# A change to a kernel

A Trainium2 kernel in raw Bass. Each change is traced through the code before it is run; then its result is given, and at the end why.

## The inputs

The reference program's inputs, by name, type and shape:

~~~text
x: float32 [100000, 48]
src: int32 [25000]
dst: int32 [25000]
edge_attr_40: float32 [25000, 40]
edge_weight: float32 [25000]
node_type_119: int32 [100000]
node_vec: float32 [100000]
L0_gnn_W1: float32 [48, 40]
L0_gnn_b1: float32 [48]
L0_gnn_W2: float32 [48, 48]
L0_gnn_b2: float32 [48]
L0_gnn_emb: float32 [119, 32]
L0_gnn_adaptW: float32 [32, 32]
L0_gnn_gamma: float32 [48]
L0_gnn_beta: float32 [48]
~~~

## The kernel

This version passes the check below. Parts that the changes do not touch are left out, as marked.

~~~python
from contextlib import ExitStack
import concourse.bass as bass
from concourse import mybir
ALU = mybir.AluOpType
ACT = mybir.ActivationFunctionType
BF16 = mybir.dt.bfloat16
F32 = mybir.dt.float32
I32 = mybir.dt.int32
AX_X = mybir.AxisListType.X
P = 128
N = 100000
H = 48
E = 25000
R_ATTR = 40
NZ = 119
G = 32
CUTOFF = 6.0
EPS = 1e-5
TOT_MIN = 1e-8
C = 4
EC = C * P
A = 2
B = C // A
NCH = -(-E // EC)
EPAD = NCH * EC
NT = NCH * C
RING = 4
PEEL = RING + 1
assert (NCH - PEEL) % RING == 0
W = H + 2
S = H + 1
TRASH = N
LOADS = 11
PAD_ROW = N + 2 * P
SUM_J = 784
SUM_ROWS = P * SUM_J
CLEAR_J = 28
CLEAR_REP = 4
assert SUM_ROWS > PAD_ROW and SUM_J % (CLEAR_J * CLEAR_REP) == 0
ZK = 4
ZR = ZK * P
ZW = -(-N // ZR)
NJ = N // P
REST = N - NJ * P
XJ = NJ + 1
CJ = 17
CA = 10
TRING = 4
NST = XJ // CJ
TPEEL = 6
assert (NST - TPEEL) % TRING == 0
ARENA = 11520
BK = 65
assert NST * CJ == XJ
XLOOP = (NCH - PEEL) * CJ
SET_PHASE = 10
SET_VTS = 39
SET_TOTAL = 45
TRAIL = 7
OA, OB, OC = 2, 9, 12
SPLIT = ((0, CA), (CA, CJ))
LAST = 6
def gnn_resnorm(nc, x, table, src_row, cols, src_col, weight, attr, z_rows, z_before, w1, b1, w2, emb_t, adapt_t,
                gamma, beta, out):
    sums = nc.dram_tensor("sums", (SUM_ROWS, S), F32, kind="Internal").ap()
    ctx = ExitStack()
    with ctx:
        def sb(name, shape, dt):
            return ctx.enter_context(nc.sbuf_tensor(name, shape, dt))
        def sem(name):
            return ctx.enter_context(nc.semaphore(name))
        def bank(name):
            return ctx.enter_context(nc.psum_tensor(name, [P, 512], F32))
# ... lines 74 to 76 left out
        def carve(n, dt=F32, parts=P):
            size = n if dt != BF16 else -(-n // 2)
            at[0] += size
            assert at[0] <= ARENA
            a = arena[0:parts, at[0] - size:at[0]]
            return (a if dt == F32 else a.bitcast(dt))[:, 0:n]
        def carve3(j, k, dt=F32, parts=P):
            return carve(j * k, dt, parts).rearrange("p (j k) -> p j k", k=k)
        row = [carve(EC, I32) for _ in range(2)]
        att = [carve(B * P, parts=A * R_ATTR) for _ in range(2)]
        hid = carve(B * P, parts=A * H + 1)
        clear = carve(CLEAR_J * S)
        over = at[0]
        mask = [carve(2 * 3 * P) for _ in range(2)]
# ... lines 91 to 99 left out
        onehot = carve(EC, BF16)
        gated = carve3(C, H)
# ... lines 102 to 106 left out
        col = [carve(C, I32) for _ in range(RING)]
        tg = [carve3(C, W) for _ in range(RING)]
        idx = [carve(C, I32) for _ in range(RING)]
        zb = carve(C, BF16)
        msg = carve3(C, H)
        rhs = carve3(C, S)
        agg = [carve3(C, S) for _ in range(2)]
        wj_a, wb_a = carve(C), carve(C)
        cnt, moved, adapt, z2 = carve(C), carve(C), carve(C), carve(C)
        picked = carve3(C, NZ, BF16)
        found = carve3(C, ZW, BF16)
        msum = carve3(C, 1)
        xsum = carve3(2 * CJ, 1)
        srci = carve(NT, I32)
        srcf, trash, cw, zcol = carve(NT), carve(NT), carve(NT), carve(NT)
        zdiff = carve3(ZK, ZW, BF16)
        tri = carve(2 * P)
        ident = carve(P, BF16)
# ... lines 125 to 127 left out
        types = carve(NZ)
        nodes = carve(ZW)
        w1s = carve(A * H, parts=A * R_ATTR)
        b1s = carve(1, parts=A * H)
        w2s = carve(A * H, parts=A * H + 1)
        embs, vts = carve(NZ, parts=G), carve(NZ, parts=G)
        adps = carve(G, parts=G)
        pair = [carve(NZ, BF16, parts=NZ) for _ in range(3)]
# ... lines 136 to 159 left out
        ps = [ctx.enter_context(nc.psum_tensor(f"ps{n}", [P, 2, 512], F32)) for n in range(4)]
        p_type, p_hid = ps[0][:, 0, :], ps[0][:, 1, :]
        p_gate, p_pair = ps[1][:, 0, :], ps[1][:, 1, :]
# ... lines 163 to 167 left out
        s_xp = [sem(f"s_xp{r}") for r in range(RING)]
        s_clear = sem("s_clear")
        s_zero = sem("s_zero")
        s_col = [sem(f"s_col{r}") for r in range(RING)]
        s_row = [sem(f"s_row{q}") for q in range(2)]
        s_tg = [sem(f"s_tg{r}") for r in range(RING)]
# ... lines 174 to 180 left out
        s_pair0 = sem("s_pair0")
        s_sin = sem("s_sin")
        s_ab = sem("s_ab")
        s_apart = sem("s_apart")
        s_look = sem("s_look")
        s_found = sem("s_found")
        s_zb = sem("s_zb")
        s_bc = sem("s_bc")
        s_oh = sem("s_oh")
        s_aa = sem("s_aa")
        s_ad = sem("s_ad")
        s_g1 = sem("s_g1")
        s_si = sem("s_si")
        s_g2 = sem("s_g2")
        s_wj = sem("s_wj")
        s_wb = sem("s_wb")
        s_gp = sem("s_gp")
        s_mask = sem("s_mask")
        s_moved = sem("s_moved")
        s_idx = sem("s_idx")
        s_m1 = sem("s_m1")
        s_m2 = sem("s_m2")
        s_msg = sem("s_msg")
        s_ag = sem("s_ag")
        s_ev = sem("s_ev")
        s_xs = sem("s_xs")
# ... lines 207 to 212 left out
        block = ctx.enter_context(nc.Block())
        def chunks(eng, body, start=PEEL, end=NCH):
            for c in range(start):
                body(c, c)
            assert start >= PEEL - 1 and (end - start) % RING == 0
            with eng.Fori(0, (end - start) // RING) as i:
                for k in range(RING):
                    body(i * RING + (start + k), start + k)
        def nth(c, first, ring, each):
            if isinstance(c, int):
                return (c // ring + 1) * each
            return (c - first % ring) * (each // ring) + each
        def row_z(q, a, b):
            n = int(a >= CA)
            return p_z[q][:, n, (a - n * CA) * H:(b - n * CA) * H].rearrange("p (j k) -> p j k", k=H)
        def turns(eng, body):
            for n in range(TPEEL):
                body(n, n, lambda lag, n=n: n >= lag)
            with eng.Fori(0, (NST - TPEEL) // TRING) as i:
                for k in range(TRING):
                    body(i * TRING + (TPEEL + k), TPEEL + k, lambda lag: True)
            for n in range(NST, NST + LAST):
                body(n, n, lambda lag, n=n: n - lag < NST)
        @block.sync
        def _(sp):
            x_v = x[0:NJ * P, :].rearrange("(p j) c -> p j c", p=P)
            for r in range(TRING):
                sp.sem_inc(s_out[r], 16)
            def load(c, f):
                r, q = f % RING, f % 2
                if f >= RING:
                    sp.wait_ge(s_msg, c - (RING - 1))
                if f == PEEL - 1:
                    sp.wait_ge(s_xpad, 1)
                    sp.dma_start(xc[:, XLOOP:NJ, :], x_v[:, XLOOP:NJ, :]).then_inc(s_x, 16)
                    sp.dma_start(xc[0:REST, NJ, :], x[NJ * P:N, :]).then_inc(s_x, 16)
                if f >= PEEL:
                    lo = (c - PEEL) * CJ
                    sp.dma_start(xc[:, bass.ds(lo, CJ), :], x_v[:, bass.ds(lo, CJ), :]).then_inc(s_xp[f % RING], 16)
                sp.dma_start(col[r][:, :], cols[bass.ds(c, 1)].rearrange("a p k -> (a p) k")).then_inc(s_col[r], 16)
                if f >= 2:
                    sp.wait_ge(s_mask, c - 1)
                    sp.wait_ge(s_g1, c - 1)
                sp.dma_start(row[q][:, :], src_row[bass.ds(c, 1), :].partition_broadcast(P).rearrange("p a k -> p (a k)")).then_inc(s_row[q], 16)
                sp.dma_start(att[q], attr[bass.ds(c, 1)].rearrange("a r k -> (a r) k")).then_inc(s_row[q], 16)
            chunks(sp, load)
            sums_v = sums[0:NJ * P, :].rearrange("(p j) c -> p j c", p=P)
            out_v = out[0:NJ * P, :].rearrange("(p j) c -> p j c", p=P)
            sp.wait_ge(s_sc, NCH * 64)
            sp.wait_ge(s_gp, NCH)
            sp.wait_ge(s_ag, NCH)
            def fetch(k, f):
                q = f % TRING
                if f >= TRING:
                    sp.wait_ge(s_t, k - (TRING - 1))
                for a, b in ((0, CJ // 2), (CJ // 2, CJ)):
                    sp.dma_start(agg_t[q][:, a:b, :], sums_v[:, bass.ds(k * CJ + a, b - a), :]).then_inc(s_agg[q], 16)
            def store(k, f):
                sp.wait_ge(s_o, k + 1)
                sp.wait_ge(s_op, k + 1)
                sp.dma_start(out_v[:, bass.ds(k * CJ, CJ), :], z_t[f % TRING]).then_inc(s_out[f % TRING], 16)
            first = TRAIL + 2
            for k in range(first):
# ... lines 276 to 284 left out
            q = last % TRING
            sp.wait_ge(s_t, last - (TRING - 1))
            sp.dma_start(agg_t[q][:, 0:CJ - 1, :], sums_v[:, last * CJ:NJ, :]).then_inc(s_agg[q], 16)
            sp.dma_start(agg_t[q][0:REST, CJ - 1, :], sums[NJ * P:N, :]).then_inc(s_agg[q], 16)
            for k in range(last - TRAIL, last):
                store(k, k)
            sp.wait_ge(s_o, NST)
            sp.wait_ge(s_op, NST)
            sp.dma_start(out_v[:, last * CJ:NJ, :], z_t[q][:, 0:CJ - 1, :]).then_inc(s_out[q], 16)
            sp.dma_start(out[NJ * P:N, :], z_t[q][0:REST, CJ - 1, :]).then_inc(s_out[q], 16)
            for r in range(TRING):
                sp.wait_ge(s_out[r], 16 * (1 + len(range(r, NST, TRING)) + (r == q)))
        @block.gpsimd
        def _(pool):
            nc.gpsimd.memset(clear, 0.0).then_inc(s_clear, 1)
            nc.gpsimd.memset(tri[:, :], 1.0).then_inc(s_cst, 1)
            nc.gpsimd.memset(ident[:, :], 0.0).then_inc(s_cst, 1)
            nc.gpsimd.iota(lane[:, :], [[0, 1]], base=0, channel_multiplier=-1,
                           allow_small_or_imprecise_dtypes=True).then_inc(s_cst, 1)
            nc.gpsimd.iota(types[:, :], [[1, NZ]], base=0, channel_multiplier=0,
                           allow_small_or_imprecise_dtypes=True).then_inc(s_cst, 1)
            nc.gpsimd.iota(trash[:, :].rearrange("p (g b) -> p g b", b=2), [[0, NT // 2], [P, 2]], base=TRASH,
                           channel_multiplier=1, allow_small_or_imprecise_dtypes=True).then_inc(s_cst, 1)
            nc.gpsimd.iota(nodes[:, :], [[1, ZW]], base=0, channel_multiplier=0,
                           allow_small_or_imprecise_dtypes=True).then_inc(s_cst, 1)
            nc.gpsimd.iota(edge[:, :], [[-P * ZW, ZK]], base=0, channel_multiplier=-ZW,
                           allow_small_or_imprecise_dtypes=True).then_inc(s_cst, 1)
            nc.gpsimd.memset(flip[:, :], -1.0).then_inc(s_cst, 1)
            nc.gpsimd.memset(identf[:, :], 0.0).then_inc(s_cst, 1)
            nc.gpsimd.memset(mean_w[:, :], 0.0).then_inc(s_cst, 1)
            nc.gpsimd.memset(ones[:, :], 1.0).then_inc(s_cst, 1)
            pool.wait_ge(s_cst, 11)
            nc.gpsimd.affine_select(out=identf[:, :], in_=identf[:, :], compare_op=ALU.not_equal, fill=1.0,
                                    base=0, pattern=[[-1, P]], channel_multiplier=1).then_inc(s_cst, 1)
            nc.gpsimd.affine_select(out=mean_w[:, :], in_=mean_w[:, :], compare_op=ALU.not_equal, fill=-1.0 / H,
                                    base=0, pattern=[[-1, P]], channel_multiplier=1).then_inc(s_cst, 1)
            nc.gpsimd.affine_select(out=flip[:, :], in_=flip[:, :], compare_op=ALU.not_equal, fill=1.0,
                                    base=0, pattern=[[P, ZK]], channel_multiplier=1).then_inc(s_cst, 1)
            nc.gpsimd.affine_select(out=tri[:, P:2 * P], in_=tri[:, P:2 * P], compare_op=ALU.is_ge, fill=0.0,
                                    base=0, pattern=[[-1, P]], channel_multiplier=1).then_inc(s_cst, 1)
            nc.gpsimd.affine_select(out=ident[:, :], in_=ident[:, :], compare_op=ALU.not_equal, fill=1.0,
                                    base=0, pattern=[[-1, P]], channel_multiplier=1).then_inc(s_cst, 1)
            def gather(c, f, ts):
                r = f % RING
                if 0 in ts:
                    pool.wait_ge(s_col[r], nth(c, f, RING, 16))
                    if f >= RING:
                        pool.wait_ge(s_msg, c - (RING - 1))
                pool.sem_inc(s_pool, 1)
                for t in ts:
                    pool.indirect_dma_start(tg[r][:, t, :], None, table, bass.IndirectOffsetOnAxis(
                        ap=col[r][:, t:t + 1], axis=0)).then_inc(s_tg[r], 16)
            def scatter(c, f, g):
                r, q = f % RING, f % 2
# ... lines 339 to 346 left out
                for t in (2 * g, 2 * g + 1):
                    pool.indirect_dma_start(sums, bass.IndirectOffsetOnAxis(ap=idx[r][:, t:t + 1], axis=0),
                                            agg[q][:, t, :], None, compute_op=ALU.add).then_inc(s_sc, 16)
            LAG = 3
            def turn(c, f):
                gather(c, f, (0, 1))
                if f >= LAG:
                    scatter(c - LAG, f - LAG, 0)
                gather(c, f, (2, 3))
                if f >= LAG:
                    scatter(c - LAG, f - LAG, 1)
# ... lines 358 to 361 left out
            def turn_t(n, f, on):
                if on(3):
                    k, q, h = n - 3, (f - 3) % TRING, (f - 3) % 2
                    pool.wait_ge(s_r1, k + 1)
                    nc.gpsimd.tensor_tensor(y_t[q], y_t[q], rs1[h][:, :, :].broadcast_to([P, CJ, H]), ALU.mult).then_inc(s_u, 1)
                if on(1):
                    k, q, h = n - 1, (f - 1) % TRING, (f - 1) % 2
# ... lines 369 to 372 left out
                    nc.gpsimd.tensor_tensor(y_t[q], agg_t[q][:, :, 0:H], rt[h][:, :, :].broadcast_to([P, CJ, H]),
                                            ALU.mult).then_inc(s_t, 1)
                if on(3):
                    k, q = n - 3, (f - 3) % TRING
                    pool.wait_ge(s_u, k + 1)
                    nc.gpsimd.tensor_tensor(y_t[q], y_t[q], gam[:, :, :].broadcast_to([P, CJ, H]), ALU.mult).then_inc(s_v, 1)
            turns(pool, turn_t)
        @block.scalar
        def _(act):
            big = CLEAR_J * CLEAR_REP
            zeros = clear.rearrange("p (a k) -> p a k", a=1).broadcast_to([P, CLEAR_REP, CLEAR_J * S])
            def zero(n):
                act.dma_start(sums.rearrange("(p j) c -> p (j c)", p=P)[:, n * big * S:(n + 1) * big * S].rearrange(
                    "p (a k) -> p a k", a=CLEAR_REP), zeros).then_inc(s_zero, 16)
            act.dma_start(srci[:, :], src_col).then_inc(s_w, 16)
            act.dma_start(wt[:, :], weight).then_inc(s_w, 16)
            act.dma_start(embs[:, :], emb_t).then_inc(s_w, 16)
            act.dma_start(adps[:, :], adapt_t).then_inc(s_w, 16)
            act.wait_ge(s_clear, 1)
# ... lines 392 to 394 left out
            act.dma_start(w1s[:, :], w1).then_inc(s_w, 16)
            act.dma_start(b1s[:, :], b1).then_inc(s_w, 16)
            act.dma_start(w2s[:, :], w2).then_inc(s_w, 16)
            act.dma_start(gam[:, 0, :], gamma.partition_broadcast(P).rearrange("p a k -> p (a k)")).then_inc(s_w, 16)
            act.dma_start(bet[:, 0, :], beta.partition_broadcast(P).rearrange("p a k -> p (a k)")).then_inc(s_w, 16)
            for n in range(1, SUM_J // big):
                zero(n)
# ... lines 402 to 404 left out
            act.wait_ge(s_set, SET_TOTAL)
            def compare(c, f, ks):
                if 0 in ks:
                    act.wait_ge(s_row[f % 2], nth(c, f, 2, 32))
                    if f >= 1:
                        act.wait_ge(s_look, 2 * c)
                for k in ks:
                    last = nc.scalar.activation(above[:, k, :], row[f % 2], ACT.Sign, bias=edge[:, k:k + 1])
                if ZK - 1 in ks:
                    last.then_inc(s_ab, 1)
            def layer(c, f):
                act.wait_ge(s_g1, c + 1)
                if f >= 1:
                    act.wait_ge(s_g2, c)
                nc.scalar.activation(hid[0:A * H, :], p_hid[0:A * H, 0:B * P], ACT.Silu, bias=b1s).then_inc(s_si, 1)
            def turn(c, f, more=True):
                act.wait_ge(s_bc, c + 1)
                nc.scalar.activation(apart, p_type[:, 0:EC], ACT.Abs, bias=lane).then_inc(s_apart, 1)
                act.wait_ge(s_apart, c + 1)
                if f >= 1:
                    act.wait_ge(s_aa, c)
                nc.scalar.activation(onehot, apart, ACT.Relu, scale=-1.0, bias=1.0).then_inc(s_oh, 1)
                if more:
                    compare(c + 1, f + 1, (0,))
                if f >= 1:
                    evacuate(c - 1, f - 1)
                if more:
                    compare(c + 1, f + 1, (1, 2, 3))
                    layer(c + 1, f + 1)
                act.wait_ge(s_g2, c + 1)
                act.wait_ge(s_wb, c + 1)
                if f >= 1:
                    act.wait_ge(s_m1, c)
                for t in range(C):
                    last = nc.scalar.activation(gated[:, t, :], p_gate[:, t * H:(t + 1) * H], ACT.Identity,
                                                scale=wj_a[:, t:t + 1], bias=wb_a[:, t:t + 1])
                last.then_inc(s_gp, 1)
            def evacuate(c, f):
                act.wait_ge(s_ag, c + 1)
                if f >= 2:
                    act.wait_ge(s_sc, (c - 1) * 64)
                nc.scalar.activation(agg[f % 2], p_agg[:, 0:C * S].rearrange("p (t k) -> p t k", k=S),
                                     ACT.Copy).then_inc(s_ev, 1)
            compare(0, 0, range(ZK))
            layer(0, 0)
            chunks(act, turn, PEEL - 1, NCH - 1)
            turn(NCH - 1, NCH - 1, more=False)
            evacuate(NCH - 1, NCH - 1)
            def scaled(k, f, a, b):
                q = f % TRING
                for j in range(a, b):
                    last = nc.scalar.activation(z_t[q][:, j, :], row_z(q, j, j + 1)[:, 0, :], ACT.Copy, scale=rs2[q][:, j, :])
                return last
            def turn_t(n, f, on):
# ... lines 459 to 469 left out
                if on(2):
                    k = n - 2
                    act.wait_ge(s_s1, k + 1)
                    if f >= 3:
                        act.wait_ge(s_r1, k)
                    nc.scalar.activation(sd[0][:, :, :], ss[0][:, :, :], ACT.Sqrt, scale=1.0 / H, bias=eps[:, :]).then_inc(s_d1, 1)
                if on(6):
                    scaled(n - 6, f - 6, OA, OB)
                if on(5):
                    k = n - 5
                    act.wait_ge(s_s2, k + 1)
                    if f >= 6:
                        act.wait_ge(s_r2, k)
                    nc.scalar.activation(sd[1][:, :, :], ss[1][:, :, :], ACT.Sqrt, scale=1.0 / H, bias=eps[:, :]).then_inc(s_d2, 1)
                if on(6):
                    act.wait_ge(s_op, n - 5)
# ... lines 486 to 494 left out
        def _(dve):
            done = [0]
            def link(ins):
                done[0] += 1
                ins.then_inc(s_set, 1)
                dve.wait_ge(s_set, done[0])
            V = nc.vector
# ... lines 502 to 541 left out
            s_vts = done[0]
            dve.wait_ge(s_pair0, 1)
            link(V.tensor_copy(prest[:, :], p_pair[0:NZ, 0:NZ]))
            for n in range(3):
                link(V.tensor_copy(pair[n][:, :], prest[:, :]))
                if n < 2:
                    link(V.tensor_tensor(prest[:, :], prest[:, :], pair[n][:, :], ALU.subtract))
            assert done[0] == SET_TOTAL and s_vts == SET_VTS
            def select(c, f, g):
                dve.wait_ge(s_look, c * 2 + (g + 1))
                for b in range(2):
                    t = 2 * g + b
                    last = V.scalar_tensor_tensor(found[:, t, :], nodes[:, :], zcol[:, bass.ds(c * C + t, 1)],
                                                  p_look[g][:, b * ZW:(b + 1) * ZW], ALU.is_equal, ALU.mult,
                                                  accum_out=z2[:, t:t + 1])
                last.then_inc(s_found, 1)
            def multiply(c, f):
                dve.wait_ge(s_gp, c + 1)
                V.tensor_tensor(msg[:, :, :], gated[:, :, :], tg[f % RING][:, :, 0:H], ALU.mult).then_inc(s_m1, 1)
            def average(c, f):
                dve.wait_ge(s_m1, c + 1)
                V.reduce_sum(msum[:, :, :], msg[:, :, :], axis=AX_X).then_inc(s_m2, 1)
            def centre(c, f):
                if f >= 1:
                    dve.wait_ge(s_ag, c)
                V.tensor_copy(rhs[:, :, H], tg[f % RING][:, :, H])
                dve.wait_ge(s_m2, c + 1)
                V.scalar_tensor_tensor(rhs[:, :, 0:H], msum[:, :, :].broadcast_to([P, C, H]), -1.0 / H,
                                       msg[:, :, :], ALU.mult, ALU.add).then_inc(s_msg, 1)
            def chunk(c, f):
                r, q = f % RING, f % 2
                select(c, f, 0)
                if f >= 1:
                    multiply(c - 1, f - 1)
                select(c, f, 1)
                if f >= 1:
                    average(c - 1, f - 1)
                dve.wait_ge(s_found, c * 2 + 2)
                V.tensor_scalar(zb, z2[:, :], 0.5, None, ALU.mult).then_inc(s_zb, 1)
                if f >= 1:
                    centre(c - 1, f - 1)
                dve.wait_ge(s_row[q], nth(c, f, 2, 32))
                if f >= 2:
                    dve.wait_ge(s_ag, c - 1)
                if f >= 1:
                    dve.wait_ge(s_moved, c)
                dve.wait_ge(s_ab, c + 1)
                for g in range(2):
                    for b in range(2):
                        t = 2 * g + b
                        last = V.scalar_tensor_tensor(
                            mask[q][:, g * 3 * P + b * P:g * 3 * P + b * P + (b + 1) * P],
                            row[q][:, 2 * g * P:(2 * g + b + 1) * P], srcf[:, bass.ds(c * C + t, 1)],
                            tri[:, (1 - b) * P:2 * P], ALU.is_equal, ALU.mult, accum_out=cnt[:, t:t + 1])
                last.then_inc(s_mask, 1)
                if f >= PEEL:
                    lo = (c - PEEL) * CJ
                    dve.wait_ge(s_xp[f % RING], (c - f) * (16 // RING) + 16)
                    V.reduce_sum(xsum[:, 0:CJ, :], xc[:, bass.ds(lo, CJ), :], axis=AX_X).then_inc(s_xs, 1)
                dve.wait_ge(s_mask, c + 1)
                V.scalar_tensor_tensor(moved[:, :], cnt[:, :], 1.5, trash[:, bass.ds(c * C, C)],
                                       ALU.is_gt, ALU.mult).then_inc(s_moved, 1)
                dve.wait_ge(s_tg[r], nth(c, f, RING, 64))
                if f >= 1:
                    dve.wait_ge(s_gp, c)
                V.tensor_tensor(wj_a[:, :], cw[:, bass.ds(c * C, C)], tg[r][:, :, H], ALU.mult).then_inc(s_wj, 1)
                dve.wait_ge(s_moved, c + 1)
                if f >= RING:
                    dve.wait_ge(s_sc, (c - (RING - 1)) * 64)
                V.tensor_tensor(idx[r][:, :], moved[:, :], srcf[:, bass.ds(c * C, C)], ALU.add).then_inc(s_idx, 1)
                dve.wait_ge(s_aa, c + 1)
                for t in range(C):
                    last = V.scalar_tensor_tensor(picked[:, t, :], types[:, :], tg[r][:, t, H + 1:H + 2].bitcast(I32),
                                                  p_pair[:, t * NZ:(t + 1) * NZ], ALU.is_equal, ALU.mult,
                                                  accum_out=adapt[:, t:t + 1])
                last.then_inc(s_ad, 1)
                dve.wait_ge(s_wj, c + 1)
                dve.wait_ge(s_ad, c + 1)
                V.tensor_tensor(wb_a[:, :], wj_a[:, :], adapt[:, :], ALU.mult).then_inc(s_wb, 1)
                if f >= PEEL:
                    dve.wait_ge(s_xs, c - (PEEL - 1))
                    V.scalar_tensor_tensor(xc[:, bass.ds(lo, CJ), :], xsum[:, 0:CJ, :].broadcast_to([P, CJ, H]), -1.0 / H,
                                           xc[:, bass.ds(lo, CJ), :], ALU.mult, ALU.add).then_inc(s_xd, 1)
            chunks(dve, chunk)
            multiply(NCH - 1, NCH - 1)
            average(NCH - 1, NCH - 1)
            centre(NCH - 1, NCH - 1)
            dve.wait_ge(s_x, 32)
            lo = XLOOP
            V.reduce_sum(xsum[:, :, :], xc[:, lo:XJ, :], axis=AX_X).then_inc(s_xs, 1)
            dve.wait_ge(s_xs, NCH - PEEL + 1)
            V.scalar_tensor_tensor(xc[:, lo:XJ, :], xsum[:, :, :].broadcast_to([P, XJ - lo, H]), -1.0 / H,
                                   xc[:, lo:XJ, :], ALU.mult, ALU.add).then_inc(s_xd, 1)
            def turn_t(n, f, on):
                if on(2):
                    k = n - 2
                    dve.wait_ge(s_q1, k + 1)
                    if f >= 3:
                        dve.wait_ge(s_d1, k)
                    V.reduce_sum(ss[0][:, :, :], sq1, axis=AX_X).then_inc(s_s1, 1)
                if on(4):
                    k, q, h = n - 4, (f - 4) % TRING, (f - 4) % 2
                    dve.wait_ge(s_v, k + 1)
                    if f >= 6:
                        dve.wait_ge(s_z, k - 1)
                    V.reduce_sum(vsum[h][:, :, :], y_t[q], axis=AX_X).then_inc(s_vs, 1)
                if on(2):
                    k, h = n - 2, (f - 2) % 2
# ... lines 650 to 653 left out
                if on(5):
                    k = n - 5
                    dve.wait_ge(s_q2, k + 1)
                    if f >= 6:
                        dve.wait_ge(s_d2, k)
                    V.reduce_sum(ss[1][:, :, :], sq2, axis=AX_X).then_inc(s_s2, 1)
                if on(1):
                    k, q = n - 1, (f - 1) % TRING
                    dve.wait_ge(s_t, k + 1)
                    V.tensor_tensor(y_t[q], y_t[q], xc[:, bass.ds(k * CJ, CJ), :], ALU.add).then_inc(s_y, 1)
                if on(0):
                    r = f % TRING
                    dve.wait_ge(s_agg[r], nth(n, f, TRING, 32))
                    if f >= 1:
                        dve.wait_ge(s_rt, n)
                    V.tensor_scalar(rm[:, :, :], agg_t[r][:, :, H:S], TOT_MIN, None, ALU.max).then_inc(s_rm, 1)
                if on(5):
                    k, q = n - 5, (f - 5) % TRING
                    dve.wait_ge(s_d2, k + 1)
                    dve.wait_ge(s_out[q], nth(k, f - 5, TRING, 16))
                    V.reciprocal(rs2[q][:, :, :], sd[1][:, :, :]).then_inc(s_r2, 1)
                if on(0):
# ... lines 676 to 679 left out
                if on(5):
                    k, q = n - 5, (f - 5) % TRING
                    dve.wait_ge(s_r2, k + 1)
                    V.tensor_tensor(z_t[q][:, OC:CJ, :], row_z(q, OC, CJ), rs2[q][:, OC:CJ, :].broadcast_to([P, CJ - OC, H]),
                                    ALU.mult).then_inc(s_op, 1)
            turns(dve, turn_t)
        @block.tensor
        def _(pe):
            mm = nc.tensor.matmul
            pe.wait_ge(s_w, 16 * LOADS)
            mm(p_hid[0:G, 0:NZ], adps[:, :], embs[:, :], start=True, stop=True).then_inc(s_vt, 1)
            pe.wait_ge(s_set, SET_VTS)
            mm(p_pair[0:NZ, 0:NZ], embs[:, :], vts[:, :], start=True, stop=True).then_inc(s_pair0, 1)
            pe.wait_ge(s_set, SET_TOTAL)
            pe.wait_ge(s_cst, 16)
            def layer1(c, f):
                pe.wait_ge(s_row[f % 2], nth(c, f, 2, 32))
                if f >= 1:
                    pe.wait_ge(s_si, c)
                pe.sem_inc(s_pe, 1)
                mm(p_hid[0:A * H, 0:B * P], w1s, att[f % 2], start=True, stop=True).then_inc(s_g1, 1)
            def lookup(c, f):
                pe.wait_ge(s_ab, c + 1)
                for g in range(2):
                    if f >= 1:
                        pe.wait_ge(s_found, 2 * c - (1 - g))
                    for b in range(2):
                        t = 2 * g + b
                        for k in range(ZK):
                            last = mm(p_look[g][:, b * ZW:(b + 1) * ZW], above[:, k, t * P:(t + 1) * P],
                                      zdiff[:, k, :], start=(k == 0), stop=(k == ZK - 1))
                    last.then_inc(s_look, 1)
            def layer2(c, f):
                pe.wait_ge(s_si, c + 1)
                if f >= 1:
                    pe.wait_ge(s_gp, c)
                for b in range(B):
                    last = mm(p_gate[:, b * A * H:(b + 1) * A * H], hid[:, b * P:(b + 1) * P], w2s,
                              start=True, stop=True)
                last.then_inc(s_g2, 1)
            def group(c, f):
                pe.wait_ge(s_msg, c + 1)
                if f >= 1:
                    pe.wait_ge(s_ev, c)
                mk = mask[f % 2]
                for g in range(2):
                    o = g * 3 * P
                    t = 2 * g
                    mm(p_agg[:, t * S:(t + 1) * S], mk[:, o:o + P], rhs[:, t, :], start=True, stop=False)
                    mm(p_agg[:, t * S:(t + 1) * S], mk[:, o + P:o + 2 * P], rhs[:, t + 1, :], start=False, stop=True)
                    last = mm(p_agg[:, (t + 1) * S:(t + 2) * S], mk[:, o + 2 * P:o + 3 * P], rhs[:, t + 1, :],
                              start=True, stop=True)
                last.then_inc(s_ag, 1)
            def turn(c, f, more=True):
                pe.wait_ge(s_zb, c + 1)
                if f >= 1:
                    pe.wait_ge(s_oh, c)
                for t in range(C):
                    last = mm(p_type[:, t * P:(t + 1) * P], zb[:, t:t + 1].broadcast_to([P, P]), ident[:, :],
                              start=True, stop=True)
                last.then_inc(s_bc, 1)
                if f >= 1:
                    group(c - 1, f - 1)
                pe.wait_ge(s_oh, c + 1)
                if f >= 1:
                    pe.wait_ge(s_ad, c)
                for t in range(C):
                    for n in range(3):
                        last = mm(p_pair[:, t * NZ:(t + 1) * NZ], onehot[0:NZ, t * P:(t + 1) * P], pair[n],
                                  start=(n == 0), stop=(n == 2))
                last.then_inc(s_aa, 1)
                if more:
                    layer1(c + 1, f + 1)
                    lookup(c + 1, f + 1)
                    layer2(c + 1, f + 1)
            layer1(0, 0)
            lookup(0, 0)
            layer2(0, 0)
            chunks(pe, turn, PEEL - 1, NCH - 1)
            turn(NCH - 1, NCH - 1, more=False)
            group(NCH - 1, NCH - 1)
            def turn_t(n, f, on):
                if not on(4):
                    return
                k, q, h = n - 4, (f - 4) % TRING, (f - 4) % 2
                pe.wait_ge(s_out[q], nth(k, f - 4, TRING, 16))
                pe.sem_inc(s_pe, 1)
                for a, b in SPLIT:
                    mm(row_z(q, a, b), ones[:, :], bet_k[:, :, :].broadcast_to([BK, b - a, H]), start=True, stop=False)
                    mm(row_z(q, a, b), identf[:, :], xc[:, bass.ds(k * CJ + a, b - a), :], start=False, stop=False)
                pe.wait_ge(s_v, k + 1)
                pe.sem_inc(s_pe, 1)
                for a, b in SPLIT:
                    last = mm(row_z(q, a, b), identf[:, :], y_t[q][:, a:b, :], start=False, stop=False)
                last.then_inc(s_pv, 1)
                pe.wait_ge(s_vs, k + 1)
                pe.sem_inc(s_pe, 1)
                for a, b in SPLIT:
# ... lines 778 to 780 left out
def kernel(x, src, dst, edge_attr_40, edge_weight, node_type_119, node_vec, L0_gnn_W1, L0_gnn_b1, L0_gnn_W2, L0_gnn_b2,
# ... lines 782 to 785 left out
    def padded(a, fill):
        rows = np.full((EPAD - E,) + a.shape[1:], fill, a.dtype)
        return np.concatenate([np.asarray(a), rows])
# ... lines 789 to 803 left out
    arrays = {
# ... lines 805 to 815 left out
        "in_b1": np.tile(np.asarray(L0_gnn_b1), A).reshape(A * H, 1),
# ... lines 817 to 824 left out
    args = [nc.dram_tensor(k, a.shape, mybir.dt.from_np(a.dtype), kind="ExternalInput").ap() for k, a in arrays.items()]
    out = nc.dram_tensor("out", (N, H), F32, kind="ExternalOutput").ap()
# ... lines 827 to 830 left out
~~~

## The check

Each version is built for the chip and then run in the instruction-level simulator with its race detector on. The run must end, and the outputs must be finite and agree with the reference within bounds. A version can fail by a data race, a semaphore race, a deadlock, NaN or inf, wrong values, a read of memory that it has not written, or a refusal by the build. The simulator fills memory that was never written with NaN and refuses most reads of bytes that still belong to an earlier tile.

## Change 1, to the kernel above

~~~diff
--- before.py
+++ after.py
@@ -238,24 +238,29 @@
             x_v = x[0:NJ * P, :].rearrange("(p j) c -> p j c", p=P)
             for r in range(TRING):
                 sp.sem_inc(s_out[r], 16)
-            def load(c, f):
-                r, q = f % RING, f % 2
-                if f >= RING:
-                    sp.wait_ge(s_msg, c - (RING - 1))
+            def load(m, f, ahead=True):
+                if ahead:
+                    r = f % RING
+                    if f >= RING:
+                        sp.wait_ge(s_tg[r], nth(m, f, RING, 64) - 64)
+                    sp.dma_start(col[r][:, :], cols[bass.ds(m, 1)].rearrange("a p k -> (a p) k")).then_inc(s_col[r], 16)
+                if f >= 2:
+                    c, q = m - 2, f % 2
+                    if f >= 4:
+                        sp.wait_ge(s_mask, c - 1)
+                        sp.wait_ge(s_g1, c - 1)
+                    sp.dma_start(row[q][:, :], src_row[bass.ds(c, 1), :].partition_broadcast(P).rearrange("p a k -> p (a k)")).then_inc(s_row[q], 16)
+                    sp.dma_start(att[q], attr[bass.ds(c, 1)].rearrange("a r k -> (a r) k")).then_inc(s_row[q], 16)
                 if f == PEEL - 1:
                     sp.wait_ge(s_xpad, 1)
                     sp.dma_start(xc[:, XLOOP:NJ, :], x_v[:, XLOOP:NJ, :]).then_inc(s_x, 16)
                     sp.dma_start(xc[0:REST, NJ, :], x[NJ * P:N, :]).then_inc(s_x, 16)
-                if f >= PEEL:
-                    lo = (c - PEEL) * CJ
+                if ahead and f >= PEEL:
+                    lo = (m - PEEL) * CJ
                     sp.dma_start(xc[:, bass.ds(lo, CJ), :], x_v[:, bass.ds(lo, CJ), :]).then_inc(s_xp[f % RING], 16)
-                sp.dma_start(col[r][:, :], cols[bass.ds(c, 1)].rearrange("a p k -> (a p) k")).then_inc(s_col[r], 16)
-                if f >= 2:
-                    sp.wait_ge(s_mask, c - 1)
-                    sp.wait_ge(s_g1, c - 1)
-                sp.dma_start(row[q][:, :], src_row[bass.ds(c, 1), :].partition_broadcast(P).rearrange("p a k -> p (a k)")).then_inc(s_row[q], 16)
-                sp.dma_start(att[q], attr[bass.ds(c, 1)].rearrange("a r k -> (a r) k")).then_inc(s_row[q], 16)
             chunks(sp, load)
+            load(NCH, NCH, ahead=False)
+            load(NCH + 1, NCH + 1, ahead=False)
             sums_v = sums[0:NJ * P, :].rearrange("(p j) c -> p j c", p=P)
             out_v = out[0:NJ * P, :].rearrange("(p j) c -> p j c", p=P)
             sp.wait_ge(s_sc, NCH * 64)
@@ -301,7 +306,7 @@
             nc.gpsimd.memset(ident[:, :], 0.0).then_inc(s_cst, 1)
             nc.gpsimd.iota(lane[:, :], [[0, 1]], base=0, channel_multiplier=-1,
                            allow_small_or_imprecise_dtypes=True).then_inc(s_cst, 1)
-            nc.gpsimd.iota(types[:, :], [[1, NZ]], base=0, channel_multiplier=0,
+            nc.gpsimd.iota(types[:, :], [[2, NZ]], base=0, channel_multiplier=0,
                            allow_small_or_imprecise_dtypes=True).then_inc(s_cst, 1)
             nc.gpsimd.iota(trash[:, :].rearrange("p (g b) -> p g b", b=2), [[0, NT // 2], [P, 2]], base=TRASH,
                            channel_multiplier=1, allow_small_or_imprecise_dtypes=True).then_inc(s_cst, 1)
@@ -347,7 +352,7 @@
                 for t in (2 * g, 2 * g + 1):
                     pool.indirect_dma_start(sums, bass.IndirectOffsetOnAxis(ap=idx[r][:, t:t + 1], axis=0),
                                             agg[q][:, t, :], None, compute_op=ALU.add).then_inc(s_sc, 16)
-            LAG = 3
+            LAG = 4
             def turn(c, f):
                 gather(c, f, (0, 1))
                 if f >= LAG:
@@ -412,25 +417,19 @@
                     last = nc.scalar.activation(above[:, k, :], row[f % 2], ACT.Sign, bias=edge[:, k:k + 1])
                 if ZK - 1 in ks:
                     last.then_inc(s_ab, 1)
-            def layer(c, f):
-                act.wait_ge(s_g1, c + 1)
-                if f >= 1:
-                    act.wait_ge(s_g2, c)
-                nc.scalar.activation(hid[0:A * H, :], p_hid[0:A * H, 0:B * P], ACT.Silu, bias=b1s).then_inc(s_si, 1)
-            def turn(c, f, more=True):
+            def one_hot(c, f):
                 act.wait_ge(s_bc, c + 1)
                 nc.scalar.activation(apart, p_type[:, 0:EC], ACT.Abs, bias=lane).then_inc(s_apart, 1)
                 act.wait_ge(s_apart, c + 1)
                 if f >= 1:
                     act.wait_ge(s_aa, c)
                 nc.scalar.activation(onehot, apart, ACT.Relu, scale=-1.0, bias=1.0).then_inc(s_oh, 1)
-                if more:
-                    compare(c + 1, f + 1, (0,))
-                if f >= 1:
-                    evacuate(c - 1, f - 1)
-                if more:
-                    compare(c + 1, f + 1, (1, 2, 3))
-                    layer(c + 1, f + 1)
+            def layer(c, f):
+                act.wait_ge(s_g1, c + 1)
+                if f >= 1:
+                    act.wait_ge(s_g2, c)
+                nc.scalar.activation(hid[0:A * H, :], p_hid[0:A * H, 0:B * P], ACT.Silu, bias=b1s).then_inc(s_si, 1)
+            def gates(c, f):
                 act.wait_ge(s_g2, c + 1)
                 act.wait_ge(s_wb, c + 1)
                 if f >= 1:
@@ -445,7 +444,19 @@
                     act.wait_ge(s_sc, (c - 1) * 64)
                 nc.scalar.activation(agg[f % 2], p_agg[:, 0:C * S].rearrange("p (t k) -> p t k", k=S),
                                      ACT.Copy).then_inc(s_ev, 1)
+            def turn(c, f, more=True):
+                if more:
+                    compare(c + 1, f + 1, (0,))
+                    one_hot(c + 1, f + 1)
+                gates(c, f)
+                if f >= 1:
+                    evacuate(c - 1, f - 1)
+                if more:
+                    compare(c + 1, f + 1, (1,))
+                    layer(c + 1, f + 1)
+                    compare(c + 1, f + 1, (2, 3))
             compare(0, 0, range(ZK))
+            one_hot(0, 0)
             layer(0, 0)
             chunks(act, turn, PEEL - 1, NCH - 1)
             turn(NCH - 1, NCH - 1, more=False)
@@ -547,6 +558,11 @@
                 if n < 2:
                     link(V.tensor_tensor(prest[:, :], prest[:, :], pair[n][:, :], ALU.subtract))
             assert done[0] == SET_TOTAL and s_vts == SET_VTS
+            def partner(c, f):
+                dve.wait_ge(s_tg[f % RING], nth(c, f, RING, 64))
+                if f >= 1:
+                    dve.wait_ge(s_bc, c)
+                V.tensor_copy(zb, tg[f % RING][:, :, H + 1].bitcast(I32)).then_inc(s_zb, 1)
             def select(c, f, g):
                 dve.wait_ge(s_look, c * 2 + (g + 1))
                 for b in range(2):
@@ -555,77 +571,72 @@
                                                   p_look[g][:, b * ZW:(b + 1) * ZW], ALU.is_equal, ALU.mult,
                                                   accum_out=z2[:, t:t + 1])
                 last.then_inc(s_found, 1)
-            def multiply(c, f):
-                dve.wait_ge(s_gp, c + 1)
-                V.tensor_tensor(msg[:, :, :], gated[:, :, :], tg[f % RING][:, :, 0:H], ALU.mult).then_inc(s_m1, 1)
-            def average(c, f):
-                dve.wait_ge(s_m1, c + 1)
-                V.reduce_sum(msum[:, :, :], msg[:, :, :], axis=AX_X).then_inc(s_m2, 1)
-            def centre(c, f):
-                if f >= 1:
-                    dve.wait_ge(s_ag, c)
-                V.tensor_copy(rhs[:, :, H], tg[f % RING][:, :, H])
-                dve.wait_ge(s_m2, c + 1)
-                V.scalar_tensor_tensor(rhs[:, :, 0:H], msum[:, :, :].broadcast_to([P, C, H]), -1.0 / H,
-                                       msg[:, :, :], ALU.mult, ALU.add).then_inc(s_msg, 1)
-            def chunk(c, f):
-                r, q = f % RING, f % 2
+            def compare(c, f, g):
+                q = f % 2
+                if g == 0:
+                    dve.wait_ge(s_row[q], nth(c, f, 2, 32))
+                    if f >= 2:
+                        dve.wait_ge(s_ag, c - 1)
+                    if f >= 1:
+                        dve.wait_ge(s_moved, c)
+                for b in range(2):
+                    t = 2 * g + b
+                    last = V.scalar_tensor_tensor(
+                        mask[q][:, g * 3 * P + b * P:g * 3 * P + b * P + (b + 1) * P],
+                        row[q][:, 2 * g * P:(2 * g + b + 1) * P], srcf[:, bass.ds(c * C + t, 1)],
+                        tri[:, (1 - b) * P:2 * P], ALU.is_equal, ALU.mult, accum_out=cnt[:, t:t + 1])
+                if g == 1:
+                    last.then_inc(s_mask, 1)
+            def chunk(c, f, more=True):
+                r = f % RING
+                if more:
+                    partner(c + 1, f + 1)
                 select(c, f, 0)
-                if f >= 1:
-                    multiply(c - 1, f - 1)
+                compare(c, f, 0)
                 select(c, f, 1)
-                if f >= 1:
-                    average(c - 1, f - 1)
+                dve.wait_ge(s_aa, c + 1)
                 dve.wait_ge(s_found, c * 2 + 2)
-                V.tensor_scalar(zb, z2[:, :], 0.5, None, ALU.mult).then_inc(s_zb, 1)
-                if f >= 1:
-                    centre(c - 1, f - 1)
-                dve.wait_ge(s_row[q], nth(c, f, 2, 32))
-                if f >= 2:
-                    dve.wait_ge(s_ag, c - 1)
-                if f >= 1:
-                    dve.wait_ge(s_moved, c)
-                dve.wait_ge(s_ab, c + 1)
-                for g in range(2):
-                    for b in range(2):
-                        t = 2 * g + b
-                        last = V.scalar_tensor_tensor(
-                            mask[q][:, g * 3 * P + b * P:g * 3 * P + b * P + (b + 1) * P],
-                            row[q][:, 2 * g * P:(2 * g + b + 1) * P], srcf[:, bass.ds(c * C + t, 1)],
-                            tri[:, (1 - b) * P:2 * P], ALU.is_equal, ALU.mult, accum_out=cnt[:, t:t + 1])
-                last.then_inc(s_mask, 1)
-                if f >= PEEL:
-                    lo = (c - PEEL) * CJ
-                    dve.wait_ge(s_xp[f % RING], (c - f) * (16 // RING) + 16)
+                for t in range(C):
+                    last = V.scalar_tensor_tensor(picked[:, t, :], types[:, :], z2[:, t:t + 1],
+                                                  p_pair[:, t * NZ:(t + 1) * NZ], ALU.is_equal, ALU.mult,
+                                                  accum_out=adapt[:, t:t + 1])
+                last.then_inc(s_ad, 1)
+                if f >= 1:
+                    dve.wait_ge(s_gp, c)
+                V.tensor_tensor(wj_a[:, :], cw[:, bass.ds(c * C, C)], tg[r][:, :, H], ALU.mult).then_inc(s_wj, 1)
+                dve.wait_ge(s_wj, c + 1)
+                dve.wait_ge(s_ad, c + 1)
+                V.tensor_tensor(wb_a[:, :], wj_a[:, :], adapt[:, :], ALU.mult).then_inc(s_wb, 1)
+                compare(c, f, 1)
+                piece = f >= PEEL - 1 and more
+                if piece:
+                    lo = (c - (PEEL - 1)) * CJ
+                    dve.wait_ge(s_xp[(f + 1) % RING], (c - f) * (16 // RING) + 16)
                     V.reduce_sum(xsum[:, 0:CJ, :], xc[:, bass.ds(lo, CJ), :], axis=AX_X).then_inc(s_xs, 1)
                 dve.wait_ge(s_mask, c + 1)
                 V.scalar_tensor_tensor(moved[:, :], cnt[:, :], 1.5, trash[:, bass.ds(c * C, C)],
                                        ALU.is_gt, ALU.mult).then_inc(s_moved, 1)
-                dve.wait_ge(s_tg[r], nth(c, f, RING, 64))
-                if f >= 1:
-                    dve.wait_ge(s_gp, c)
-                V.tensor_tensor(wj_a[:, :], cw[:, bass.ds(c * C, C)], tg[r][:, :, H], ALU.mult).then_inc(s_wj, 1)
+                dve.wait_ge(s_gp, c + 1)
+                V.tensor_tensor(msg[:, :, :], gated[:, :, :], tg[r][:, :, 0:H], ALU.mult).then_inc(s_m1, 1)
                 dve.wait_ge(s_moved, c + 1)
                 if f >= RING:
                     dve.wait_ge(s_sc, (c - (RING - 1)) * 64)
                 V.tensor_tensor(idx[r][:, :], moved[:, :], srcf[:, bass.ds(c * C, C)], ALU.add).then_inc(s_idx, 1)
-                dve.wait_ge(s_aa, c + 1)
-                for t in range(C):
-                    last = V.scalar_tensor_tensor(picked[:, t, :], types[:, :], tg[r][:, t, H + 1:H + 2].bitcast(I32),
-                                                  p_pair[:, t * NZ:(t + 1) * NZ], ALU.is_equal, ALU.mult,
-                                                  accum_out=adapt[:, t:t + 1])
-                last.then_inc(s_ad, 1)
-                dve.wait_ge(s_wj, c + 1)
-                dve.wait_ge(s_ad, c + 1)
-                V.tensor_tensor(wb_a[:, :], wj_a[:, :], adapt[:, :], ALU.mult).then_inc(s_wb, 1)
-                if f >= PEEL:
-                    dve.wait_ge(s_xs, c - (PEEL - 1))
+                if f >= 1:
+                    dve.wait_ge(s_ag, c)
+                V.tensor_copy(rhs[:, :, H], tg[r][:, :, H])
+                dve.wait_ge(s_m1, c + 1)
+                V.reduce_sum(msum[:, :, :], msg[:, :, :], axis=AX_X).then_inc(s_m2, 1)
+                if piece:
+                    dve.wait_ge(s_xs, c - (PEEL - 2))
                     V.scalar_tensor_tensor(xc[:, bass.ds(lo, CJ), :], xsum[:, 0:CJ, :].broadcast_to([P, CJ, H]), -1.0 / H,
                                            xc[:, bass.ds(lo, CJ), :], ALU.mult, ALU.add).then_inc(s_xd, 1)
-            chunks(dve, chunk)
-            multiply(NCH - 1, NCH - 1)
-            average(NCH - 1, NCH - 1)
-            centre(NCH - 1, NCH - 1)
+                dve.wait_ge(s_m2, c + 1)
+                V.scalar_tensor_tensor(rhs[:, :, 0:H], msum[:, :, :].broadcast_to([P, C, H]), -1.0 / H,
+                                       msg[:, :, :], ALU.mult, ALU.add).then_inc(s_msg, 1)
+            partner(0, 0)
+            chunks(dve, chunk, PEEL - 1, NCH - 1)
+            chunk(NCH - 1, NCH - 1, more=False)
             dve.wait_ge(s_x, 32)
             lo = XLOOP
             V.reduce_sum(xsum[:, :, :], xc[:, lo:XJ, :], axis=AX_X).then_inc(s_xs, 1)
@@ -689,15 +700,40 @@
             pe.wait_ge(s_w, 16 * LOADS)
             mm(p_hid[0:G, 0:NZ], adps[:, :], embs[:, :], start=True, stop=True).then_inc(s_vt, 1)
             pe.wait_ge(s_set, SET_VTS)
-            mm(p_pair[0:NZ, 0:NZ], embs[:, :], vts[:, :], start=True, stop=True).then_inc(s_pair0, 1)
+            mm(p_pair[0:NZ, 0:NZ], vts[:, :], embs[:, :], start=True, stop=True).then_inc(s_pair0, 1)
             pe.wait_ge(s_set, SET_TOTAL)
             pe.wait_ge(s_cst, 16)
+            def spread(c, f):
+                pe.wait_ge(s_zb, c + 1)
+                if f >= 1:
+                    pe.wait_ge(s_apart, c)
+                for t in range(C):
+                    last = mm(p_type[:, t * P:(t + 1) * P], zb[:, t:t + 1].broadcast_to([P, P]), ident[:, :],
+                              start=True, stop=True)
+                last.then_inc(s_bc, 1)
             def layer1(c, f):
                 pe.wait_ge(s_row[f % 2], nth(c, f, 2, 32))
                 if f >= 1:
                     pe.wait_ge(s_si, c)
                 pe.sem_inc(s_pe, 1)
                 mm(p_hid[0:A * H, 0:B * P], w1s, att[f % 2], start=True, stop=True).then_inc(s_g1, 1)
+            def pairs(c, f):
+                pe.wait_ge(s_oh, c + 1)
+                if f >= 1:
+                    pe.wait_ge(s_ad, c)
+                for t in range(C):
+                    for n in range(3):
+                        last = mm(p_pair[:, t * NZ:(t + 1) * NZ], onehot[0:NZ, t * P:(t + 1) * P], pair[n],
+                                  start=(n == 0), stop=(n == 2))
+                last.then_inc(s_aa, 1)
+            def layer2(c, f):
+                pe.wait_ge(s_si, c + 1)
+                if f >= 1:
+                    pe.wait_ge(s_gp, c)
+                for b in range(B):
+                    last = mm(p_gate[:, b * A * H:(b + 1) * A * H], hid[:, b * P:(b + 1) * P], w2s,
+                              start=True, stop=True)
+                last.then_inc(s_g2, 1)
             def lookup(c, f):
                 pe.wait_ge(s_ab, c + 1)
                 for g in range(2):
@@ -709,14 +745,6 @@
                             last = mm(p_look[g][:, b * ZW:(b + 1) * ZW], above[:, k, t * P:(t + 1) * P],
                                       zdiff[:, k, :], start=(k == 0), stop=(k == ZK - 1))
                     last.then_inc(s_look, 1)
-            def layer2(c, f):
-                pe.wait_ge(s_si, c + 1)
-                if f >= 1:
-                    pe.wait_ge(s_gp, c)
-                for b in range(B):
-                    last = mm(p_gate[:, b * A * H:(b + 1) * A * H], hid[:, b * P:(b + 1) * P], w2s,
-                              start=True, stop=True)
-                last.then_inc(s_g2, 1)
             def group(c, f):
                 pe.wait_ge(s_msg, c + 1)
                 if f >= 1:
@@ -731,30 +759,20 @@
                               start=True, stop=True)
                 last.then_inc(s_ag, 1)
             def turn(c, f, more=True):
-                pe.wait_ge(s_zb, c + 1)
-                if f >= 1:
-                    pe.wait_ge(s_oh, c)
-                for t in range(C):
-                    last = mm(p_type[:, t * P:(t + 1) * P], zb[:, t:t + 1].broadcast_to([P, P]), ident[:, :],
-                              start=True, stop=True)
-                last.then_inc(s_bc, 1)
+                if more:
+                    spread(c + 1, f + 1)
                 if f >= 1:
                     group(c - 1, f - 1)
-                pe.wait_ge(s_oh, c + 1)
-                if f >= 1:
-                    pe.wait_ge(s_ad, c)
-                for t in range(C):
-                    for n in range(3):
-                        last = mm(p_pair[:, t * NZ:(t + 1) * NZ], onehot[0:NZ, t * P:(t + 1) * P], pair[n],
-                                  start=(n == 0), stop=(n == 2))
-                last.then_inc(s_aa, 1)
                 if more:
                     layer1(c + 1, f + 1)
+                    pairs(c + 1, f + 1)
+                    layer2(c + 1, f + 1)
                     lookup(c + 1, f + 1)
-                    layer2(c + 1, f + 1)
+            spread(0, 0)
             layer1(0, 0)
+            pairs(0, 0)
+            layer2(0, 0)
             lookup(0, 0)
-            layer2(0, 0)
             chunks(pe, turn, PEEL - 1, NCH - 1)
             turn(NCH - 1, NCH - 1, more=False)
             group(NCH - 1, NCH - 1)
~~~

### Trace

1. Hunks in order.
   - SP `load`: `col` for chunk m, but `row`/`att` for c = m-2; the `s_msg` wait is dropped and `s_tg[r]` added; two tail calls.
   - Pool: `types` iota step 1 to 2; `LAG` 3 to 4.
   - ACT: `one_hot`, `gates` split out; new `turn` order; `one_hot(0, 0)` in the prologue.
   - DVE: new `partner` (writes `zb` from `tg`), mask work split into `compare`, message work moved into the same chunk, `wait_ge(s_ab)` gone, x pieces one chunk earlier, loop from PEEL-1.
   - PE: operands of the `p_pair` setup matmul swapped; `spread`, `pairs` split out, `spread` one chunk ahead, `layer2` before `lookup`.

2. Counts. NCH = 49. `chunks(dve, chunk, PEEL - 1, NCH - 1)` peels 0..3, loops 11x4 for 4..47, and then 48 is called. 44 % 4 = 0, so the assert holds. SP runs m = 0..48, then 49 and 50 with `ahead=False`: c = 47, 48, q = 1, 0, which match their parity. Rows cover 0..48 once each.

3. Does `col[r]` get overwritten while a gather uses it? `nth(m, f, RING, 64) - 64` gives 64 at m = 4, (5-1)*16 = 64 at m = 5, 768 at m = 48. That is completion of gather m-4, all four DMAs at 16. Gather m itself needs `s_col` from this load, so no other increment can meet the wait. The gather's `s_col` wait was passed before it was issued, so `s_col` has one load in flight.

4. Row reuse. Row c waits `s_mask >= c-1` and `s_g1 >= c-1`: chunk c-2 is masked and its `att` consumed. ACT also reads `row` in its Sign pass, and the DVE `s_ab` wait is removed. Is that reader still covered? `select(c, f, 0)` waits `s_look >= 2c+1`; `lookup` waits `pe.wait_ge(s_ab, c + 1)`; `compare` on DVE follows `select`. So `s_mask` still implies `s_ab`. The readers' `s_row` waits have also been passed by then, so its count cannot be met by a mixture.

5. x pieces. At c = 4+4i+k DVE waits `s_xp[(5+k)%4] >= 16i+16`, and the load is m = c+1, the i-th on that semaphore. Slices agree: (c-4)*17 against (m-5)*17. Can load m+4 add early increments? Load m' issues after `s_mask >= m'-3`, i.e. mask of chunk m'-4; the wait on the previous load of that semaphore was in chunk m'-5, earlier on DVE. Ordered. Pieces run c = 4..47, 44 of them; `s_xs` waits c-3 = 1..44, then 45 at the tail, equal to NCH-PEEL+1.

6. Values. The old code made `zb` from half of `z2`, so `z2` holds twice the source type. `types` is now 2j and `picked` compares it with `z2`, so column j equals the source type. `zb` takes the partner's integer type, at most 118, exact in bf16. Rows of `pair` are therefore partner types. Old p_pair[a,b] = emb[a]·vt[b]; new p_pair[a,b] = vt[a]·emb[b], with a partner and b source. The same product is chosen. Both layouts keep the edge on the partition and t in the free axis. Any use of `types` in left-out setup lines cannot be judged.

7. New operand legality. `tg[...][:, :, H + 1].bitcast(I32)` is a [P, 4] SBUF pattern of step 50, copied by VectorE to bf16 SBUF; int32 and bf16 are converted there. `z2[:, t:t+1]` is a [P,1] fp32 scalar, with one PSUM tensor input `p_pair`. Both fit the rules of the Trainium skill's "PSUM — Partial Sum Buffer", which allows one PSUM tensor input.

8. First reads. `partner(0, 0)` waits 64 on `s_tg[0]`, writes `zb`; `spread(0,0)` waits `s_zb >= 1`, after `s_cst` 16 for `ident`. `z2` is read after `s_found >= 2c+2`, a needed same-engine wait. `tg[c]` in chunk c was awaited by `partner` in chunk c-1. `adapt` and `wj_a` are awaited by `s_ad`, `s_wj`; `msg`, `msum` by `s_m1`, `s_m2`.

9. Reuse of PSUM and its users. `p_type`: spread(c) waits `s_apart >= c`. `zb`: partner(c) waits `s_bc >= c`. `onehot`: Relu waits `s_aa >= c`. `p_pair`: `pairs` waits `s_ad >= c`. `p_gate`: `layer2` waits `s_gp >= c`. `p_hid`: `layer1` waits `s_si >= c`; `hid`: `layer` waits `s_g2 >= c`. `p_look[g]`: `s_found >= 2c-1+g`. `gated` waits `s_m1 >= c`; `rhs` waits `s_ag >= c`; `mask[q]` waits `s_ag >= c-1`. `p_agg`: group(c-1) waits `s_ev >= c-1`. No bank is met by two engines unguarded.

10. Is there a cycle at a middle trip c = 10? DVE partner(11) needs gather 11, which needs `s_msg >= 8`. PE spread(11) needs that and `s_apart >= 11` from ACT turn 9. ACT turn 10: one_hot(11) needs spread(11) and pairs(10), then gates(10) needs layer2(10) from PE turn 9 and `s_wb >= 11`. DVE reaches `wb` with pairs(10), lookup(10) and gates(9), all of turn 9. Then msg(10) follows gates(10). `s_ag >= 10` is group(9) in PE turn 10, right after spread(11). PE pairs(11) needs `s_ad >= 11`, before DVE's `s_gp` wait. No cycle.

11. Start: ACT one_hot(0) waits spread(0), PE's first item; layer(0) waits layer1(0), next; layer2(0) then lookup(0), whose `s_ab` came first on ACT. SP gives rows 0 and 1 at m = 2, 3 without waits. End: turn 48 does gates(48), evacuate(47), evacuate(48); group(47), group(48). It ends.

12. `LAG` 4. Turn c issues scatter(c-4). DVE's idx wait at chunk c, `(c-3)*64`, needs scatter(c-4), in Pool turn c, whose gather needs `s_msg >= c-3` and col(c). evacuate(c) waits `(c-1)*64`, scatter(c-2), in Pool turn c+2, needing `s_msg >= c-1` and col(c+2). Column c+2 needs gather(c-2) and, through the preceding load, mask(c-3). All are earlier. `idx` ring 4 and `agg` ring 2 remain guarded.

13. In the Pool loop, f-LAG is now 1..4 instead of 2..5. Parity and ring position stay right. The scatter's own waits and the Pool tail are left out, so a guard there keyed on f cannot be checked.

14. Third phase. PE turn_t(k = 0) reads `xc` after group(48), which waited `s_msg >= 49`; every piece's subtraction precedes that on DVE. `p_type` and `p_hid` readers ended before gates(48), hence before msg(48). SP's fetch waits on `s_sc`, `s_gp`, `s_ag` stay and cover the reused space.

15. Forecast: no printed line yields a fault. The riskiest new access is the DMA into `row[q]` against ACT's Sign read without `s_ab`; the `s_look` wait in `select`, behind PE's `s_ab` wait, closes it. The remaining doubt is the unseen scatter and Pool tail under `LAG = 4`. A pass is expected.

Verdict before the run: it passes the check (chance of passing: 82 in 100).

### Result

The version passed the check.

## Why change 1 passed

A near version deadlocked:

~~~text
DeadlockException: Deadlock detected!
simulate(): machine quiescent with 8 timeline(s) still parked — deadlock:
  Core 0: DVE waits for an instruction of its own.
  The program has branches, so an instruction said to be still to come may never run.
  Core 0: DVE is stuck at I-1963 (TensorScalarPtr, kernel.py:631): s_xs (Sem150) is 4 and must be >= 5. DVE I-1932 (TensorReduce, kernel.py:614) adds 1 on each pass of its loop, and DVE is stuck in that loop at I-1963; 4 more instructions would add to it.
[cut]
~~~

From that version to this one:

~~~diff
--- before.py
+++ after.py
@@ -609,7 +609,8 @@
                 V.tensor_tensor(wb_a[:, :], wj_a[:, :], adapt[:, :], ALU.mult).then_inc(s_wb, 1)
                 compare(c, f, 1)
-                if f >= PEEL:
-                    lo = (c - PEEL) * CJ
-                    dve.wait_ge(s_xp[f % RING], (c - f) * (16 // RING) + 16)
+                piece = f >= PEEL - 1 and more
+                if piece:
+                    lo = (c - (PEEL - 1)) * CJ
+                    dve.wait_ge(s_xp[(f + 1) % RING], (c - f) * (16 // RING) + 16)
                     V.reduce_sum(xsum[:, 0:CJ, :], xc[:, bass.ds(lo, CJ), :], axis=AX_X).then_inc(s_xs, 1)
                 dve.wait_ge(s_mask, c + 1)
@@ -627,6 +628,6 @@
                 dve.wait_ge(s_m1, c + 1)
                 V.reduce_sum(msum[:, :, :], msg[:, :, :], axis=AX_X).then_inc(s_m2, 1)
-                if f >= PEEL:
-                    dve.wait_ge(s_xs, c - (PEEL - 1))
+                if piece:
+                    dve.wait_ge(s_xs, c - (PEEL - 2))
                     V.scalar_tensor_tensor(xc[:, bass.ds(lo, CJ), :], xsum[:, 0:CJ, :].broadcast_to([P, CJ, H]), -1.0 / H,
                                            xc[:, bass.ds(lo, CJ), :], ALU.mult, ALU.add).then_inc(s_xd, 1)
~~~

The easiest break is the gate on the x pieces. `chunks(dve, chunk, PEEL - 1, NCH - 1)` peels f = 0..3 and builds loop bodies with f = 4..7, reused for c = 4..47. A gate on `f` is settled while the program is built, so it holds or fails for a body on all 11 trips.

The near version kept `f >= PEEL`. Its f = 4 body never issued the piece. On the first trip c = 5, 6, 7 raised `s_xs` to 3; c = 8 was skipped; c = 9 raised it to 4 and then waited `c - (PEEL - 1)` = 5. The message shows exactly that: `s_xs` is 4 and must be >= 5. The cause follows from the code's loop helper, and the message confirms the count.

Here `piece = f >= PEEL - 1 and more` admits all four bodies. At c = 4 the wait `c - (PEEL - 2)` is 1, and at c = 47 it is 44. The slice `lo = (c - (PEEL - 1)) * CJ` runs from 0 to 731 and ends at XLOOP = 748. `s_xp[(f + 1) % RING]` names the load m = c + 1 of that slice. `more` keeps chunk 48 out, and the last reduction makes the 45 that `NCH - PEEL + 1` asks for.

The trace in hindsight. The forecast was right. Step 5 decided it: semaphore choice, slice and the counts 1..44 and 45 recount correctly. It took "Pieces run c = 4..47" without testing the gate against the loop body f = 4, which is where the near version failed.

Step 14 is false in "every piece's subtraction precedes that on DVE": 44 of the 45 do; the one over `xc[:, lo:XJ, :]` with `lo = XLOOP` is issued after the message that makes `s_msg` 49. The step's k = 0 read does not touch it.

Step 13's f range rests on the left-out Pool loop call, and step 12 on a partly left-out `scatter`. The pass settles both doubts for the simulator. Step 6's unseen uses of `types` gave no wrong value; the chip was not run.

To carry over. When an unrolled loop's start moves, test every gate on the body index against the first body inside the loop, since a gate that fails there skips that chunk on every trip, and recount the semaphore waits that assume one increment per chunk.
